# A change to a kernel

A Trainium2 kernel in raw Bass. Each change is traced through the code before it is run; then its result is given, and at the end why.

## The inputs

From the reference program:

~~~python
kernel_name = 'mk_seq_postln_d1_jaxref_r8_635b28'
~~~

The reference program's inputs, by name, type and shape:

~~~text
L0_attn_hidden_states: float32 [4, 256, 512]
L0_attn_in_proj_w: float32 [18560, 512]
L0_attn_conv_w: float32 [10240, 1, 4]
L0_attn_conv_b: float32 [10240]
L0_attn_dt_bias: float32 [128]
L0_attn_A_log: float32 [128]
L0_attn_D: float32 [128]
L0_attn_norm_w: float32 [8192]
L0_attn_out_proj_w: float32 [512, 8192]
L0_ffn_gate_wq: int32 [1376, 512]
L0_ffn_gate_scale: float32 [1376]
L0_ffn_up_wq: int32 [1376, 512]
L0_ffn_up_scale: float32 [1376]
L0_ffn_down_wq: int32 [512, 1376]
L0_ffn_down_scale: float32 [512]
~~~

## The kernel

This version passes the check below. Parts that the changes do not touch are left out, as marked.

~~~python
from contextlib import ExitStack
import numpy as np
import concourse.bass as bass
from concourse import mybir
P = 128
F32, F32R, I32 = mybir.dt.float32, mybir.dt.float32r, mybir.dt.int32
ALU = mybir.AluOpType
ACT = mybir.ActivationFunctionType
AX = mybir.AxisListType
BATCH, L, HID = 4, 256, 512
TOK = BATCH * L
NH, HD, NG, NST = 128, 64, 8, 128
# ... lines 13 to 15 left out
KC = HID // P
TT = TOK // P
NBLK = DIN // P
GB = NBLK // NG
HALF = TOK // 2
SC = L + P
FFN = 1376
FB = -(-FFN // P)
LATE = 8
# ... lines 25 to 29 left out
def build(nc, hid_t, hid_n, dt_pack, bc_pack, in_pack, out_pack, gu_pack, down_pack, ffn_scale,
# ... lines 31 to 33 left out
    with ExitStack() as ctx:
        def sb(name, shape, dt=F32):
            return ctx.enter_context(nc.sbuf_tensor(name, shape, dt))
        def sem(name):
            return ctx.enter_context(nc.semaphore(name))
        x_hi = sb("x_hi", [P, KC, TOK])
        x_lo = sb("x_lo", [P, KC, TOK])
# ... lines 41 to 43 left out
        wo_raw = sb("wo_raw", [P, 2, 514])
# ... lines 45 to 53 left out
        dt_relu, dt_e, dt_l, dt_t = (work[:, (3 + i) * TOK:(4 + i) * TOK] for i in range(4))
        yt_hi = sb("yt_hi", [P, 2, 4, P])
        yt_lo = sb("yt_lo", [P, 2, 4, P])
        acc = sb("acc", [P, TT, HID])
        x_raw = acc[:, :, :].rearrange("p a b -> p (a b)").rearrange("p (k t) -> p k t", k=KC)
# ... lines 59 to 62 left out
        xc = sb("xc", [P, 2, HALF])
# ... lines 64 to 66 left out
        dsc = sq[:, 0:HID // P, :].rearrange("p a b -> p (a b)")
# ... lines 68 to 70 left out
        ident = sb("ident", [P, P])
        ones = sb("ones", [P, 4])
        dtp = sb("dtp", [P, 2])
# ... lines 74 to 80 left out
        std_inv = sb("std_inv", [P, TT])
        fsc = sb("fsc", [P, 2, FB])
        ip = ctx.enter_context(nc.psum_tensor("ip", [P, 2, 512], F32))
        tr = ctx.enter_context(nc.psum_tensor("tr", [P, 2, 512], F32))
# ... lines 85 to 91 stand in the diff
        g_stored = [sem("g_stored_even"), sem("g_stored_odd")]
        cum_stored, out_stored = sem("cum_stored"), sem("out_stored")
        pool_const, stair_done, x_hi_done, x_lo_done = sem("pool_const"), sem("stair_done"), sem("x_hi_done"), sem("x_lo_done")
        w_hi_done, w_lo_done, prm_done = sem("w_hi_done"), sem("w_lo_done"), sem("prm_done")
        wo_scaled = sem("wo_scaled")
        wo_hi_done, wo_lo_done = sem("wo_hi_done"), sem("wo_lo_done")
        ip_done, ip_free = sem("ip_done"), sem("ip_free")
        dt_pool = sem("dt_pool")
        dt_act, dt_dve, dt_ready = sem("dt_act"), sem("dt_dve"), sem("dt_ready")
        tap0_done, conv_done, tanh_done, silu_done = sem("tap0_done"), sem("conv_done"), sem("tanh_done"), sem("silu_done")
        gtanh_done = sem("gtanh_done")
        g_mm, g_evac, g_masked = sem("g_mm"), sem("g_evac"), sem("g_masked")
        tr_done, tr_free = sem("tr_done"), sem("tr_free")
        exp_done, m_done, diag_done = sem("exp_done"), sem("m_done"), sem("diag_done")
        y_free, y_mul = sem("y_free"), sem("y_mul")
        yhi_done, ylo_done, yt_used = sem("yhi_done"), sem("ylo_done"), sem("yt_used")
        sq_done, red_done, ss_done, ms_done, inv_done = (sem(n) for n in ("sq_done", "red_done", "ss_done", "ms_done", "inv_done"))
        out_done, out_free = sem("out_done"), sem("out_free")
        stat_done, aggr_done, normed = sem("stat_done"), sem("aggr_done"), sem("normed")
        ln_var, ln_inv = sem("ln_var"), sem("ln_inv")
        fsc_done, dsc_in = sem("fsc_done"), sem("dsc_in")
# ... lines 113 to 120 stand in the diff
        def group_loop(engine):
            return nc.Fori(0, NG - 1, engines=bass.OrderedEngineSet([engine.engine]), hint_back_edge=True)
        def r(ap):
            return ap.bitcast(F32R)
        def bc_bank(j):
            return (ip if j < 2 else yp)[:, j % 2, :]
        def bc_act(par):
            return x_act if par else g_act
        def chunk_tile(c):
            return c // 2, 4 * (c % 2)
# ... lines 131 to 140 stand in the diff
            def raw_free(s):
                sp.wait_ge(w_lo_done, s - 1)
                sp.wait_ge(prm_done, s - 1)
            def load_bc(s, par):
                raw_free(s)
                sp.dma_start(w_raw[:, par, :], bc_pack[s - 1]).then_inc(raw_in[par], 16)
            def load_in(k, par):
                raw_free(k + 9)
                sp.dma_start(w_raw[:, par, 0:1029], in_pack[k]).then_inc(raw_in[par], 16)
            def store_g(g, par):
# ... lines 151 to 157 stand in the diff
                for par in range(2):
                    load_bc(pair * 2 + par, par)
                    store_g(pair * 2 + (par - 4), par)
            load_bc(8, 0)
            store_g(4, 0)
# ... lines 163 to 166 left out
            sp.dma_start(g_sb[:, :, :], g_scratch[0]).then_inc(g_in, 16)
            def load_out(k, par):
                sp.wait_ge(y_free, k * 2)
                sp.wait_ge(wo_lo_done, k * 2)
                sp.dma_start(wo_raw[:, par, :], out_pack[k]).then_inc(wo_in[par], 16)
            def load_cum(k, q):
                rows = cum_scratch.rearrange("q (k h) (b t) -> k q (h b) t", h=2, b=2)[k, q]
                to_rows = cum_i[:, q, :, :, :].rearrange("p h b c -> p (h b) c")
                for p in range(0, P, STAIR):
                    for to, of in ((p, p), (L + p, P + p)):
                        n = L - of
                        sp.dma_start(to_rows[p:p + STAIR, :, to:to + n],
                                     rows[:, of:L].unsqueeze(0).broadcast_to([STAIR, 4, n])).then_inc(cum_in[q], 16)
            sp.dma_start(wo_raw[:, 0, :], out_pack[0]).then_inc(wo_in[0], 16)
            sp.wait_ge(dt_dve, 11)
            sp.dma_start(cum_scratch.rearrange("q h t -> h q t"),
                         dt_e[:, :].rearrange("h (q t) -> h q t", q=2)).then_inc(cum_stored, 16)
# ... lines 184 to 188 left out
            for par in range(2):
                sp.wait_ge(g_stored[par], 16 * NG // 2)
# ... lines 191 to 198 left out
            with group_loop(sp) as g:
# ... lines 200 to 203 left out
                sp.dma_start(g_sb[:, :, :], g_scratch[g + 1]).then_inc(g_in, 16)
# ... lines 205 to 208 left out
            def load_gu(n, par):
                if isinstance(n, int) and n < 2:
# ... lines 211 to 213 left out
                sp.dma_start(w_raw[:, par, 0:1024].bitcast(I32), gu_pack[n]).then_inc(f_raw_in[par], 16)
            def load_down(n, par):
                if isinstance(n, int) and n == 0:
                    sp.wait_ge(wo_lo_done, 2 + 2 * NBLK)
                    sp.wait_ge(y_free, 2 + 2 * NBLK)
                    sp.wait_ge(wo_hi_done, NBLK)
                elif isinstance(n, int) and n == 1:
                    pass
                else:
                    sp.wait_ge(fd_lo, n - 1)
# ... lines 224 to 229 stand in the diff
                for par in range(2):
                    load_gu(pair * 2 + par, par)
                    load_down(pair * 2 + par, par)
# ... lines 233 to 240 stand in the diff
            with sp.Fori(0, TT) as t:
                store_out(t)
            sp.wait_ge(out_stored, 16 * TT)
        @block.gpsimd
        def _(pool):
# ... lines 246 to 248 left out
            def split_lo(s, par, cols, taps):
                if taps:
                    pool.wait_ge(ip_free, (s - 1) * 4 - 2)
                pool.wait_ge(w_hi_done, s + 1)
                pool.tensor_tensor(r(w_lo[:, par, 0:cols]), w_raw[:, par, 0:cols], w_hi[:, par, 0:cols],
                                   ALU.subtract).then_inc(w_lo_done, 1)
                if taps:
                    pool.tensor_scalar(prm[:, par, 0:taps], w_raw[:, par, 1024:1024 + taps], 0.5, None,
                                       ALU.mult).then_inc(prm_done, 1)
# ... lines 258 to 262 left out
            def mask_g(g, par):
                m = mask[:, :].rearrange("p (a c) -> p a c", a=3)
                for b in range(BATCH):
                    pool.wait_ge(g_evac, g * 4 + (b + 3))
                    o = g_stage[:, par, b, :].rearrange("p (a c) -> p a c", a=3)
                    pool.tensor_tensor(o, o, m, ALU.mult).then_inc(g_masked, 1)
            pool.wait_ge(w_hi_done, 1)
            pool.tensor_tensor(r(w_lo[:, 0, 0:HID]), w_raw[:, 0, 0:HID], w_hi[:, 0, 0:HID],
                               ALU.subtract).then_inc(w_lo_done, 1)
            pool.sem_inc(prm_done, 1)
            pool.sem_inc(wo_lo_done, 2)
            pool.sem_inc(y_mul, FIRST)
            pool.wait_ge(w_hi_done, 2)
            pool.tensor_tensor(r(w_lo[:, 1, :]), w_raw[:, 1, 0:1024], w_hi[:, 1, :], ALU.subtract).then_inc(w_lo_done, 1)
# ... lines 277 to 296 stand in the diff
            split_lo(10, 0, 1024, 5)
            mask_g(7, 1)
            def inverse_roots(g, final=False):
                for t in range(TT):
                    pool.wait_ge(ms_done, g * TT + (t + 2))
# ... lines 302 to 305 left out
            def gated(k, q, par, kk, g):
                o = slice(q * HALF, (q + 1) * HALF)
# ... lines 308 to 310 left out
                pool.tensor_tensor(y_sb[:, bass.ds(kk, 1), o], x_act[:, par, o].unsqueeze(1),
                                   g_act[:, par, o].unsqueeze(1), ALU.mult).then_inc(y_mul, 1)
            def one(k, par, kk, g, ahead=True):
                pool.wait_ge(wo_hi_done, k + 1)
                pool.tensor_tensor(r(wo_lo[:, bass.ds(kk, 1), :]), wo_raw[:, par, 0:HID].unsqueeze(1),
                                   wo_hi[:, bass.ds(kk, 1), :], ALU.subtract).then_inc(wo_lo_done, 2)
# ... lines 317 to 320 left out
            for par in range(2):
                pool.wait_ge(g_stored[par], 16 * NG // 2)
            with group_loop(pool) as g:
                with pool.Fori(0, GB // 2) as pair:
# ... lines 325 to 327 left out
            with pool.Fori(0, GB // 2 - 1) as pair:
                for par in range(2):
                    one(pair * 2 + ((NG - 1) * GB + par), par, pair * 2 + par, NG - 1)
            for par in range(2):
                one(NBLK - 2 + par, par, GB - 2 + par, NG - 1, ahead=False)
            inverse_roots(NG - 1, final=True)
            for n in range(TT, 2 * TT):
                inverse_std(n)
        @block.scalar
        def _(act):
            act.sem_inc(g_evac, 2)
# ... lines 339 to 354 stand in the diff
                act.activation(dt_e[:, q * HALF:(q + 1) * HALF], ip[:, q, :], ACT.Abs,
                               bias=dtp[:, 0:1]).then_inc(dt_act, 1)
            act.wait_ge(dt_act, 3)
            act.activation(dt_e[:, :], dt_e[:, :], ACT.Exp, scale=-1.0).then_inc(dt_act, 1)
            def tap0(seq, c, bank, buf, col, par):
                act.wait_ge(ip_done, seq + 1)
                act.wait_ge(silu_done, c + 1)
                act.activation(xc[:, buf, :], bank, ACT.Identity, bias=prm[:, par, col + 4:col + 5],
                               scale=prm[:, par, col + 3:col + 4]).then_inc(tap0_done, 1)
            def tanh(seq, buf, dst):
                act.wait_ge(ip_free, seq + 1)
                act.activation(dst, xc[:, buf, :], ACT.Tanh).then_inc(tanh_done, 1)
            def stage_g(g, par, b, first=False):
                act.wait_ge(g_mm, g * 4 + (b + 1))
                if b == 0 and not first:
                    act.wait_ge(g_stored[par], (g - par) * 8)
                act.copy(g_stage[:, par, b, :], df[:, b % 2, 0:SC]).then_inc(g_evac, 1)
            def conv_bc(s, par, stage=0):
                for j in range(1, 5):
                    if stage and 2 <= j < 4:
                        stage_g(s - 2, par, j - 2, first=(stage == 1))
                    if j < 4:
                        tap0(s * 4 + (j - 2), s * 4 + (j - 4), bc_bank(j), j % 2, 5 * (j // 2), par)
                    else:
                        act.wait_ge(prm_done, s + 2)
                        tap0(s * 4 + 2, s * 4, bc_bank(0), 0, 0, 1 - par)
                    i = j - 1
                    tanh(s * 4 + (i - 2), i % 2, bc_act(par)[:, i // 2, (i % 2) * HALF:(i % 2 + 1) * HALF])
                split_hi(s + 2, par)
                if stage:
                    stage_g(s - 2, par, 2)
                    stage_g(s - 2, par, 3)
# ... lines 387 to 390 left out
            act.wait_ge(dt_act, 4)
            act.activation(dt_l[:, :], dt_e[:, :], ACT.Ln, bias=ones[:, 0:1]).then_inc(dt_act, 1)
# ... lines 393 to 429 left out
            def one(k, par, kk, g, ahead=2, last=False):
# ... lines 431 to 441 left out
                act.copy(r(wo_hi[:, bass.ds(kk, 1), :]), wo_raw[:, par, 0:HID].unsqueeze(1)).then_inc(wo_hi_done, 1)
# ... lines 443 to 461 left out
            def burst(g, final=False):
                def square(t):
                    act.wait_ge(red_done, g * TT + (t + 1))
# ... lines 465 to 476 left out
            def gu_hi(n, par):
# ... lines 478 to 482 left out
                act.copy(r(w_hi[:, par, :]), w_raw[:, par, 0:1024].bitcast(I32)).then_inc(f_hi, 1)
            def turned_hi(t):
                act.wait_ge(xt_done, t + 1)
                act.copy(r(x_hi[:, :, t * P:(t + 1) * P]),
                         tr[:, t % 2, :].rearrange("p (k t) -> p k t", k=KC)).then_inc(xt_hi, 1)
            act.wait_ge(g_evac, 2 + NG * BATCH)
            act.wait_ge(tr_free, 4)
            act.wait_ge(stair_done, 6)
            with group_loop(act) as g:
                with act.Fori(0, GB // 2 - 1) as pair:
# ... lines 493 to 495 left out
                one(g * GB + (GB - 1), 1, GB - 1, g, last=True)
                burst(g)
            with act.Fori(0, GB // 2 - 1) as pair:
                for par in range(2):
                    one(pair * 2 + ((NG - 1) * GB + par), par, pair * 2 + par, NG - 1)
            one(NBLK - 2, 0, GB - 2, NG - 1, ahead=1)
# ... lines 502 to 509 stand in the diff
                act.copy(xc[:, 0, :], ip[:, 0, :]).then_inc(fg_evac, 1)
            turned_hi(TT - 2)
            gate_out(0, 0)
            turned_hi(TT - 1)
            act.wait_ge(out_done, NG * TT + 1)
# ... lines 515 to 517 left out
            with act.Fori(1, LATE // 2) as pair:
# ... lines 519 to 529 left out
            def h_split(t, c, par):
                nb = min(4, FB - 4 * c)
                if c == 1 and not (isinstance(t, int) and t == 0):
                    act.wait_ge(fo_done, t)
                elif c == 2 or not (isinstance(t, int) and t == 0):
                    act.wait_ge(h_used, t * 2 + c // 2)
                act.copy(r(yt_hi[:, par, 0:nb, :]), h_sb[:, 4 * c:4 * c + nb, bass.ts(t, P)]).then_inc(h_hi, 1)
            act.wait_ge(fh_done, 2 * LATE + 1)
            h_split(0, 0, 0)
            h_split(0, 1, 1)
            act.wait_ge(fu_done, 2 * FB - 1)
# ... lines 541 to 543 left out
            act.wait_ge(fh_done, 2 * FB + 1)
            h_split(0, 2, 0)
            down_hi(LATE + 2, 0, late_down(LATE + 2)[0])
            for c in range(3):
                h_split(1, c, (1 + c) % 2)
            with act.Fori(1, TT // 2) as pair:
# ... lines 550 to 552 left out
        def _(dve):
            dve.sem_inc(silu_done, 2)
            dve.sem_inc(m_done, 2)
            dve.sem_inc(y_free, 2)
            dve.sem_inc(out_free, 2)
            dve.sem_inc(ylo_done, FIRST)
# ... lines 559 to 571 stand in the diff
                dve.tensor_scalar(dt_relu[:, q * HALF:(q + 1) * HALF], ip[:, q, :], dtp[:, 0:1], 0.0,
                                  ALU.add, ALU.max).then_inc(ip_free, 1)
            def tap(c, s, bank, buf, col, par):
                o = xc[:, buf, :].rearrange("p (b t) -> p b t", b=2)
                i = bank.rearrange("p (b t) -> p b t", b=2)
# ... lines 577 to 580 left out
                dve.scalar_tensor_tensor(o[:, :, s:], i[:, :, :L - s], prm[:, par, col + 3 - s:col + 4 - s],
                                         o[:, :, s:], ALU.mult,
                                         ALU.add).then_inc(conv_done if s < TAPS - 1 else ip_free, 1)
            def silu(c, buf, dst):
                dve.wait_ge(tanh_done, c + 1)
# ... lines 586 to 598 stand in the diff
                        silu(s * 4 + (i - 4), i % 2, bc_act(par)[:, i // 2, (i % 2) * HALF:(i % 2 + 1) * HALF])
                    elif not first:
# ... lines 601 to 617 stand in the diff
            dve.wait_ge(pool_const, 2)
            for b in range(BATCH):
                dve.tensor_tensor_scan(dt_e[:, b * L:(b + 1) * L], scan_ones, dt_t[:, b * L:(b + 1) * L], 0.0,
                                       ALU.mult, ALU.add).then_inc(dt_dve, 1)
            conv_bc(8, 0)
            def x_tap(k, q, s, par):
                tap(k * 2 + (32 + q), s, ip[:, q, :], q, 0, 1 - par)
            def x_silu(k, q, par):
                silu(k * 2 + (32 + q), q, x_act[:, par, q * HALF:(q + 1) * HALF])
            def gate(k, q, par):
                dve.wait_ge(gtanh_done, k * 2 + (q + 1))
                o = g_act[:, par, q * HALF:(q + 1) * HALF]
                dve.scalar_tensor_tensor(o, o, 1.0, ip[:, q, :], ALU.add, ALU.mult).then_inc(ip_free, 1)
            def x_times_dt(k, q, par):
                dve.wait_ge(tr_done, k * 2 + (5 + q))
                o = xs[:, par, 4 * q:4 * q + 4, :].rearrange("p t (h d) -> p t h d", h=2)
                i = tr[:, q, :].rearrange("p (t h d) -> p t h d", t=4, h=2)
                d = dt_tok[:, 4 * q:4 * q + 4, bass.ds(k * 2, 2)].unsqueeze(3).broadcast_to([P, 4, 2, HD])
                dve.tensor_tensor(o, i, d, ALU.mult).then_inc(tr_free, 1)
            for q in range(2):
                dve.wait_ge(tr_done, q + 1)
                dve.tensor_copy(dt_tok[:, 4 * q:4 * q + 4, :],
                                tr[:, q, :].rearrange("p (t h) -> p t h", t=4)).then_inc(tr_free, 1)
            x_tap(0, 0, 1, 0)
# ... lines 642 to 661 stand in the diff
                    dve.wait_ge(diag_done, k * 4 + (b + 1))
                dve.wait_ge(exp_done, k * 8 + (u + 1))
                dve.scalar_tensor_tensor(m_sb[:, u % 4, :], df[:, u % 2, 0:SC], 1.0, g_sb[:, b, :],
                                         ALU.min, ALU.mult).then_inc(m_done, 1)
            def y_skip(k, q, par):
                x = x_act[:, par, q * HALF:(q + 1) * HALF]
                dve.wait_ge(diag_done, k * 4 + (2 * q + 4))
                dve.scalar_tensor_tensor(x, x, wo_raw[:, par, HID + 1:HID + 2], yp[:, q, :],
                                         ALU.mult, ALU.add).then_inc(y_free, 1)
            def one(k, par, g, ahead=True, last=False):
                nxt = 1 - par
                dve.wait_ge(g_in, g * 16 + 16)
# ... lines 674 to 702 left out
            def burst(g, final=False):
                def rest(c):
                    t, b0 = chunk_tile(c)
                    dve.wait_ge(yhi_done, g * (2 * TT) + (c + 1))
                    dve.tensor_tensor(r(yt_lo[:, c % 2, :, :]), y_sb[:, b0:b0 + 4, t * P:(t + 1) * P],
                                      yt_hi[:, c % 2, :, :], ALU.subtract).then_inc(ylo_done, 1)
                def sum_squares(t):
                    dve.wait_ge(sq_done, g * TT + (t + 1))
                    dve.wait_ge(ss_done, g * TT + (t + 1))
                    dve.tensor_reduce(red[:, :], sq[:, :, :].rearrange("p k t -> p t k"), AX.X,
                                      ALU.add).then_inc(red_done, 1)
# ... lines 714 to 724 left out
                for t in range(TT):
                    dve.wait_ge(ss_done, g * TT + (t + 2))
                    dve.tensor_scalar(ms[:, t:t + 1], yp[:, 0, SS + t:SS + t + 1], 1.0 / (GB * P), 4 * EPS,
                                      ALU.mult, ALU.add).then_inc(ms_done, 1)
# ... lines 729 to 733 left out
                    dve.scalar_tensor_tensor(acc[:, t, :], ip[:, t % 2, :], inv[:, t:t + 1], acc[:, t, :],
                                             ALU.mult, ALU.add).then_inc(out_free, 1)
                    if t + 1 < TT:
                        rest(2 * t + 3)
                    if final:
                        dve.wait_ge(out_free, (NG - 1) * TT + (t + 3))
# ... lines 740 to 743 left out
            def moments(n):
                t = n % TT
                dve.bn_stats(stats[:, t, :], acc[:, t, :]).then_inc(stat_done, 1)
# ... lines 747 to 749 left out
                dve.tensor_scalar(var[:, t:t + 1], mv[:, t, 1:2], EPS, None, ALU.add).then_inc(ln_var, 1)
            def normalize(n):
                t = n % TT
                dve.wait_ge(ln_inv, n + 1)
                dve.tensor_scalar(acc[:, t, :], acc[:, t, :], mv[:, t, 0:1], std_inv[:, t:t + 1], ALU.subtract,
                                  ALU.mult).then_inc(normed, 1)
            def turned_lo(t):
                dve.wait_ge(xt_hi, t + 1)
                o = slice(t * P, (t + 1) * P)
                dve.tensor_tensor(r(x_lo[:, :, o]), tr[:, t % 2, :].rearrange("p (k t) -> p k t", k=KC),
                                  x_hi[:, :, o], ALU.subtract).then_inc(xt_lo, 1)
            def gu_lo(n, par):
                dve.wait_ge(f_hi, n + 1)
                dve.tensor_tensor(r(w_lo[:, par, :]), w_raw[:, par, 0:1024].bitcast(I32), w_hi[:, par, :],
                                  ALU.subtract).then_inc(f_lo, 1)
            dve.wait_ge(acc_in, 16)
            with group_loop(dve) as g:
                with dve.Fori(0, GB // 2 - 1) as pair:
# ... lines 768 to 770 left out
                one(g * GB + (GB - 1), 1, g, last=True)
                burst(g)
            with dve.Fori(0, GB // 2 - 1) as pair:
                for par in range(2):
                    one(pair * 2 + ((NG - 1) * GB + par), par, NG - 1)
# ... lines 776 to 784 stand in the diff
            def times_up(n, q):
                dve.wait_ge(fg_evac, n * 2 + (q + 2))
                dve.wait_ge(fu_done, n * 2 + (q + 1))
# ... lines 788 to 795 stand in the diff
            dve.wait_ge(fsc_done, 1)
            times_up(0, 0)
            times_up(0, 1)
            with dve.Fori(1, LATE // 2) as pair:
# ... lines 800 to 810 stand in the diff
            def h_rest(t, c, par):
                nb = min(4, FB - 4 * c)
                dve.wait_ge(h_hi, t * 3 + (c + 1))
                dve.tensor_tensor(r(yt_lo[:, par, 0:nb, :]), h_sb[:, 4 * c:4 * c + nb, bass.ts(t, P)],
                                  yt_hi[:, par, 0:nb, :], ALU.subtract).then_inc(h_lo, 1)
            dve.wait_ge(fh_done, 2 * LATE + 1)
            h_rest(0, 0, 0)
            h_rest(0, 1, 1)
            down_lo(LATE, 0, *late_down(LATE)[::-1])
# ... lines 820 to 826 stand in the diff
                if t + 1 < TT:
# ... lines 828 to 841 stand in the diff
        def _(pe):
            pe.sem_inc(diag_done, 2)
            pe.sem_inc(out_done, FIRST)
            pe.sem_inc(yt_used, FIRST)
            pe.sem_inc(ss_done, FIRST)
            def project(par, part, q, bank):
                n = 0
                for c in range(KC):
                    at = part * HID + c * P
                    for w, x in ((w_hi, x_hi), (w_hi, x_lo), (w_lo, x_hi)):
                        last = pe.matmul(bank, r(w[:, par, at:at + P]), r(x[:, c, q * HALF:(q + 1) * HALF]),
                                         start=(n == 0), stop=(n == 3 * KC - 1))
                        n += 1
                return last
            def unit(s, par, j):
                if j == 0:
                    pe.wait_ge(w_lo_done, s + 1)
                pe.wait_ge(ip_free, s * 4 + (j - 3))
                project(par, j // 2, j % 2, ip[:, j % 2, :]).then_inc(ip_done, 1)
            def bc_unit(s, par, j):
                if j == 0:
                    pe.wait_ge(w_lo_done, s + 1)
                pe.wait_ge(ip_free, s * 4 + (j - 5))
                project(par, j // 2, j % 2, bc_bank(j)).then_inc(ip_done, 1)
# ... lines 866 to 877 stand in the diff
            pe.wait_ge(w_lo_done, 2)
            for j in range(4):
                if j < 2:
                    pe.wait_ge(ip_free, j + 1)
                project(1, j // 2, j % 2, bc_bank(j)).then_inc(ip_done, 1)
            def group_scores(g, par, b):
                if b == 0:
                    pe.wait_ge(silu_done, g * 4 + 6)
                pe.wait_ge(g_evac, g * 4 + (b + 1))
                bc = bc_act(1 - par)
                pe.matmul(df[:, b % 2, 0:L], bc[:, 0, b * L:b * L + P], bc[:, 1, b * L:(b + 1) * L],
                          start=True, stop=True)
                pe.matmul(df[:, b % 2, L:SC], bc[:, 0, b * L + P:(b + 1) * L], bc[:, 1, b * L + P:(b + 1) * L],
                          start=True, stop=True).then_inc(g_mm, 1)
            def step(g, par, of):
                of(g + 2, par, 0)
                of(g + 2, par, 1)
                group_scores(g, par, 0)
                of(g + 2, par, 2)
                group_scores(g, par, 1)
                of(g + 2, par, 3)
                group_scores(g, par, 2)
                group_scores(g, par, 3)
            with pe.Fori(0, NG // 2 - 1) as pair:
# ... lines 902 to 926 stand in the diff
            def scan(k, b, par):
                q, o = b // 2, (b % 2) * L
                if b % 2 == 0:
                    pe.wait_ge(tr_free, k * 2 + (5 + q))
                    pe.wait_ge(y_free, k * 2 + (q + 1))
                pe.wait_ge(m_done, k * 8 + (2 * b + 4))
                for j in range(2):
                    for h in range(2):
                        cols = slice(0, L) if j == 0 else slice(L, SC)
                        last = pe.matmul(yp[h * HD:(h + 1) * HD, q, o + j * P:o + L],
# ... lines 937 to 939 left out
                last.then_inc(diag_done, 1)
# ... lines 941 to 952 left out
            def turn_normed(t):
# ... lines 954 to 956 left out
                for c in range(KC):
                    last = pe.transpose(tr[:, t % 2, c * P:(c + 1) * P], acc[:, t, c * P:(c + 1) * P], ident[:, :])
                last.then_inc(xt_done, 1)
            def burst(g, read, final=False):
                pe.wait_ge(wo_lo_done, g * (2 * GB) + (2 * GB + 2))
                for c in range(2 * TT):
# ... lines 963 to 972 left out
                    if c % 2 == 1:
                        pe.wait_ge(red_done, g * TT + (t + 2))
# ... lines 975 to 978 left out
                    for i, n in parts:
# ... lines 980 to 982 left out
                        last = pe.matmul(ip[:, t % 2, :], r(y[:, c % 2, i, :]), r(w[:, b0 + i, :]),
                                         start=(c % 2 == 0 and (i, n) == (0, 0)), stop=(c % 2 == 1 and (i, n) == (3, 2)))
                    last.then_inc(yt_used if c % 2 == 0 else out_done, 1)
# ... lines 986 to 998 left out
            def gate_up(n, par):
                pe.wait_ge(f_lo, n + 1)
                for q in range(2):
                    pe.wait_ge(fg_evac, n * 2 + (q + 1))
                    project(par, 0, q, ip[:, 0, :]).then_inc(fg_done, 1)
                    pe.wait_ge(fh_done, n * 2 + (q + 1))
                    project(par, 1, q, ip[:, 1, :]).then_inc(fu_done, 1)
            pe.wait_ge(f_lo, 1)
            pe.wait_ge(xt_lo, TT // 2)
            pe.wait_ge(out_free, NG * TT + 1)
            project(0, 0, 0, ip[:, 0, :]).then_inc(fg_done, 1)
            turn_normed(TT - 1)
            pe.wait_ge(out_free, NG * TT + 2)
            project(0, 1, 0, ip[:, 1, :]).then_inc(fu_done, 1)
            pe.wait_ge(xt_lo, TT)
            pe.wait_ge(fg_evac, 2)
            project(0, 0, 1, ip[:, 0, :]).then_inc(fg_done, 1)
            pe.wait_ge(fh_done, 2)
            project(0, 1, 1, ip[:, 1, :]).then_inc(fu_done, 1)
            gate_up(1, 1)
            with pe.Fori(1, FB // 2) as pair:
# ... lines 1020 to 1026 stand in the diff
                    nb = min(4, FB - 4 * c)
                    par = (3 * half + c) % 2
                    pe.wait_ge(h_lo, t * 3 + (c + 1))
                    pe.wait_ge(fd_lo, LATE if c < 2 else FB)
                    for i in range(nb):
                        blk = 4 * c + i
                        for n in range(3):
                            y = yt_hi if n < 2 else yt_lo
                            w = (wo_lo if n == 1 else wo_hi)[:, blk, :] if blk < LATE else late_down(blk)[n % 2]
                            last = pe.matmul(ip[:, half, :], r(y[:, par, i, :]), r(w), start=(blk == 0 and n == 0),
                                             stop=(blk == FB - 1 and n == 2))
                    if c < 2:
                        last.then_inc(h_used, 1)
                last.then_inc(fo_done, 1)
# ... lines 1041 to 1043 left out
def kernel(**inputs):
# ... lines 1045 to 1057 left out
    dt_pack = _np.concatenate([w[2 * nb + 2 * NG], a["L0_attn_dt_bias"][:, None], a["L0_attn_A_log"][:, None]], 1)
# ... lines 1059 to 1090 left out
~~~

## The check

Each version is built for the chip and then run in the instruction-level simulator with its race detector on. The run must end, and the outputs must be finite and agree with the reference within bounds. A version can fail by a data race, a semaphore race, a deadlock, NaN or inf, wrong values, a read of memory that it has not written, or a refusal by the build. The simulator fills memory that was never written with NaN and refuses most reads of bytes that still belong to an earlier tile. The race detector takes semaphore waits and drains, with what follows from them, as order. Queue order serves between TensorE's matmuls and transposes, except in the row-tile case below; on another engine it does not order a compute instruction's write after an earlier compute instruction's read, whatever the distance. It also counts as data races, when nothing orders them, two engines on one PSUM bank and 32-partition quadrant, reads included; two matmuls from different row tiles of one tiling mode into one bank and quadrant; and two Pool instructions in which different Q7 cores both read or both write the same 16 partitions, the cores being counted from each operand's start partition. A wait on an engine's compute instruction covers its earlier compute instructions. Most reads of SBUF or PSUM bytes last written under another tensor's name are refused, padding included.

## Change 1, to the kernel above

~~~diff
--- before.py
+++ after.py
@@ -85,7 +85,8 @@
         df = ctx.enter_context(nc.psum_tensor("df", [P, 2, 512], F32))
         yp = ctx.enter_context(nc.psum_tensor("yp", [P, 2, 512], F32))
         SS = 448
-        x_in, c_in, acc_in, g_in = [sem(f"x_in{c}") for c in range(KC)], sem("c_in"), sem("acc_in"), sem("g_in")
+        x_in, c_in, acc_in, g_in = [[sem(f"x_in{c}_{q}") for q in range(2)] for c in range(KC)], sem("c_in"), sem("acc_in"), sem("g_in")
+        dtp_in = sem("dtp_in")
         raw_in = [sem("raw_in_even"), sem("raw_in_odd")]
         wo_in = [sem("wo_in_even"), sem("wo_in_odd")]
         cum_in = [sem("cum_in0"), sem("cum_in1")]
@@ -113,8 +114,9 @@
         xt_done, xt_hi, xt_lo = sem("xt_done"), sem("xt_hi"), sem("xt_lo")
         f_raw_in, fd_raw_in = [sem("f_raw_in_even"), sem("f_raw_in_odd")], [sem("fd_raw_in_even"), sem("fd_raw_in_odd")]
         f_hi, f_lo, fd_hi, fd_lo = sem("f_hi"), sem("f_lo"), sem("fd_hi"), sem("fd_lo")
+        fd_scaled = sem("fd_scaled")
         fg_done, fu_done, fg_evac, fh_done = sem("fg_done"), sem("fu_done"), sem("fg_evac"), sem("fh_done")
-        h_hi, h_lo, h_used, fo_done, fo_free, fo_step = (sem(n) for n in ("h_hi", "h_lo", "h_used", "fo_done", "fo_free", "fo_step"))
+        h_hi, h_lo, h_used, fo_done, fo_free = (sem(n) for n in ("h_hi", "h_lo", "h_used", "fo_done", "fo_free"))
         def late_down(n):
             return x_hi[:, n - LATE, 0:HID], x_lo[:, n - LATE, 0:HID]
         block = ctx.enter_context(nc.Block())
@@ -131,10 +133,13 @@
         @block.sync
         def _(sp):
             sp.dma_start(w_raw[:, 0, 0:HID], dt_pack[:, 0:HID]).then_inc(raw_in[0], 16)
-            for c in range(KC):
-                sp.dma_start(x_raw[:, c, :], hid_t[:, c, :]).then_inc(x_in[c], 16)
+            for q in range(2):
+                o = slice(q * HALF, (q + 1) * HALF)
+                for c in range(KC):
+                    sp.dma_start(x_raw[:, c, o], hid_t[:, c, o]).then_inc(x_in[c][q], 16)
+                if q == 0:
+                    sp.dma_start(dtp[:, :], dt_pack[:, HID:HID + 2]).then_inc(dtp_in, 16)
             sp.dma_start(w_raw[:, 1, :], bc_pack[0]).then_inc(raw_in[1], 16)
-            sp.dma_start(dtp[:, :], dt_pack[:, HID:HID + 2]).then_inc(c_in, 16)
             sp.dma_start(mask[:, :], causal).then_inc(c_in, 16)
             sp.dma_start(ident[:, :], ident_in).then_inc(c_in, 16)
             sp.dma_start(fsc[:, :, :], ffn_scale).then_inc(c_in, 16)
@@ -151,7 +156,7 @@
                 sp.wait_ge(g_masked, g * 4 + 4)
                 sp.dma_start(g_scratch[g], g_stage[:, par, :, :]).then_inc(g_stored[par], 16)
             load_bc(2, 0)
-            sp.wait_ge(x_lo_done, KC)
+            sp.wait_ge(x_lo_done, 2 * KC)
             sp.dma_start(acc[:, :, :], hid_n).then_inc(acc_in, 16)
             load_bc(3, 1)
             with sp.Fori(2, 4) as pair:
@@ -224,6 +229,8 @@
                 sp.dma_start(wo_raw[:, par, 0:HID].bitcast(I32), down_pack[n]).then_inc(fd_raw_in[par], 16)
             load_gu(0, 0)
             load_gu(1, 1)
+            sp.wait_ge(red_done, NG * TT + 1)
+            sp.dma_start(dsc, down_scale.broadcast_to([P, HID])).then_inc(dsc_in, 16)
             load_down(0, 0)
             load_down(1, 1)
             with sp.Fori(1, LATE // 2) as pair:
@@ -233,8 +240,6 @@
             for n in range(LATE, FB):
                 load_gu(n, n % 2)
                 load_down(n, n % 2)
-            sp.wait_ge(red_done, NG * TT + 1)
-            sp.dma_start(dsc, down_scale.broadcast_to([P, HID])).then_inc(dsc_in, 16)
             def store_out(t):
                 sp.wait_ge(normed, t + (TT + 1))
                 sp.dma_start(out[:, t, :], acc[:, t, :]).then_inc(out_stored, 16)
@@ -277,20 +282,25 @@
             pool.tensor_scalar(prm[:, 1, :], w_raw[:, 1, 1024:1034], 0.5, None, ALU.mult).then_inc(prm_done, 1)
             split_lo(2, 0, 1024, 10)
             split_lo(3, 1, 1024, 10)
+            pool.wait_ge(c_in, 16 * 3)
             mask_g(0, 0)
             split_lo(4, 0, 1024, 10)
+            mask_g(1, 1)
+            split_lo(5, 1, 1024, 10)
+            mask_g(2, 0)
+            split_lo(6, 0, 1024, 10)
             pool.wait_ge(dt_dve, 7)
             pool.tensor_tensor(dt_l[:, :], dt_l[:, :], dt_t[:, :], ALU.mult).then_inc(dt_pool, 1)
+            mask_g(3, 1)
+            split_lo(7, 1, 1024, 10)
             pool.wait_ge(dt_pool, 1)
             pool.tensor_tensor(dt_l[:, :], dt_l[:, :], dt_e[:, :], ALU.mult).then_inc(dt_pool, 1)
+            mask_g(4, 0)
+            split_lo(8, 0, 1024, 10)
             pool.wait_ge(dt_pool, 2)
             pool.tensor_tensor(dt_l[:, :], dt_l[:, :], dt_relu[:, :], ALU.add).then_inc(dt_ready, 1)
             pool.wait_ge(dt_ready, 1)
             pool.tensor_scalar(dt_t[:, :], dt_l[:, :], rate[:, 0:1], -1.0, ALU.mult, ALU.mult).then_inc(dt_pool, 1)
-            with pool.Fori(2, 4) as pair:
-                for par in range(2):
-                    mask_g(pair * 2 + (par - 3), 1 - par)
-                    split_lo(pair * 2 + (par + 1), 1 - par, 1024, 10)
             mask_g(5, 1)
             split_lo(9, 1, 1024, 5)
             mask_g(6, 0)
@@ -339,16 +349,18 @@
             act.sem_inc(fg_evac, FIRST)
             act.wait_ge(raw_in[0], 16)
             act.copy(r(w_hi[:, 0, 0:HID]), w_raw[:, 0, 0:HID]).then_inc(w_hi_done, 1)
-            for c in range(KC):
-                act.wait_ge(x_in[c], 16)
-                act.copy(r(x_hi[:, c, :]), x_raw[:, c, :]).then_inc(x_hi_done, 1)
+            for q in range(2):
+                o = slice(q * HALF, (q + 1) * HALF)
+                for c in range(KC):
+                    act.wait_ge(x_in[c][q], 16)
+                    act.copy(r(x_hi[:, c, o]), x_raw[:, c, o]).then_inc(x_hi_done, 1)
             def split_hi(s, par):
                 act.wait_ge(raw_in[par], (s - par) * 8 + 16)
                 act.wait_ge(ip_done, (s - 2) * 4 + 2)
                 act.copy(r(w_hi[:, par, :]), w_raw[:, par, 0:1024]).then_inc(w_hi_done, 1)
             act.wait_ge(raw_in[1], 16)
             act.copy(r(w_hi[:, 1, :]), w_raw[:, 1, 0:1024]).then_inc(w_hi_done, 1)
-            act.wait_ge(c_in, 16 * 4)
+            act.wait_ge(dtp_in, 16)
             act.activation(rate[:, :], dtp[:, 1:2], ACT.Exp).then_inc(dt_act, 1)
             for q in range(2):
                 act.wait_ge(ip_done, q + 1)
@@ -502,8 +514,11 @@
             one(NBLK - 1, 1, GB - 1, NG - 1, ahead=0, last=True)
             burst(NG - 1, final=True)
             def down_hi(n, par, dst):
-                act.wait_ge(fd_raw_in[par], (n - par) * 8 + 16)
-                act.copy(r(dst), wo_raw[:, par, 0:HID].bitcast(I32)).then_inc(fd_hi, 1)
+                act.wait_ge(fd_scaled, n + 1)
+                src = wo_raw[:, par, 0:HID]
+                if not isinstance(n, int):
+                    src = src.unsqueeze(1)
+                act.copy(r(dst), src).then_inc(fd_hi, 1)
             def gate_out(n, q):
                 act.wait_ge(fg_done, n * 2 + (q + 1))
                 act.wait_ge(fh_done, n * 2 + (q + 1))
@@ -559,13 +574,16 @@
             dve.sem_inc(ms_done, FIRST)
             dve.sem_inc(red_done, FIRST)
             dve.sem_inc(fh_done, FIRST)
+            dve.sem_inc(fo_free, 1)
             for p in range(STAIR, P, STAIR):
                 for o in (0, L):
                     dve.memset(cum_i[p:p + STAIR, :, :, :, o:o + p], MASKED).then_inc(stair_done, 1)
-            for c in range(KC):
-                dve.wait_ge(x_hi_done, c + 1)
-                dve.tensor_tensor(r(x_lo[:, c, :]), x_raw[:, c, :], x_hi[:, c, :], ALU.subtract).then_inc(x_lo_done, 1)
-            dve.wait_ge(c_in, 16 * 4)
+            for q in range(2):
+                o = slice(q * HALF, (q + 1) * HALF)
+                for c in range(KC):
+                    dve.wait_ge(x_hi_done, q * KC + c + 1)
+                    dve.tensor_tensor(r(x_lo[:, c, o]), x_raw[:, c, o], x_hi[:, c, o], ALU.subtract).then_inc(x_lo_done, 1)
+            dve.wait_ge(dtp_in, 16)
             for q in range(2):
                 dve.wait_ge(ip_done, q + 1)
                 dve.wait_ge(dt_act, q + 2)
@@ -586,13 +604,26 @@
                 dve.scalar_tensor_tensor(dst, dst, 1.0, xc[:, buf, :], ALU.add, ALU.mult).then_inc(silu_done, 1)
             def last_silu(s, par):
                 silu(s * 4 - 1, 1, bc_act(par)[:, 1, HALF:TOK])
-            def conv_bc(s, par, first=False, reciprocals=False):
+            def dt_one(j):
+                if j == 0:
+                    dve.wait_ge(dt_act, 4)
+                    dve.tensor_scalar(dt_t[:, :], dt_e[:, :], 1.0, 1.0, ALU.add, ALU.subtract).then_inc(dt_dve, 1)
+                elif j == 1:
+                    dve.wait_ge(dt_act, 5)
+                    dve.wait_ge(dt_dve, 1)
+                    dve.scalar_tensor_tensor(dt_l[:, :], dt_t[:, :], 0.0, dt_l[:, :], ALU.is_equal,
+                                             ALU.add).then_inc(dt_dve, 1)
+                elif j == 2:
+                    dve.wait_ge(dt_dve, 2)
+                    dve.scalar_tensor_tensor(dt_t[:, :], dt_t[:, :], 0.0, dt_t[:, :], ALU.is_equal,
+                                             ALU.add).then_inc(dt_dve, 1)
+            def reciprocal(j):
+                if j == 0:
+                    dve.wait_ge(dt_dve, 3)
+                o = dt_t[:, j * L:(j + 1) * L]
+                dve.reciprocal(o, o).then_inc(dt_dve, 1)
+            def conv_bc(s, par, first=False, ones_at=False, reciprocals=()):
                 for j in range(4):
-                    if reciprocals:
-                        if j == 0:
-                            dve.wait_ge(dt_dve, 3)
-                        o = dt_t[:, j * L:(j + 1) * L]
-                        dve.reciprocal(o, o).then_inc(dt_dve, 1)
                     tap(s * 4 + (j - 4), 1, bc_bank(j), j % 2, 5 * (j // 2), par)
                     if j >= 1:
                         i = j - 1
@@ -601,17 +632,16 @@
                         last_silu(s - 1, 1 - par)
                     for back in (2, 3):
                         tap(s * 4 + (j - 4), back, bc_bank(j), j % 2, 5 * (j // 2), par)
+                    if ones_at:
+                        dt_one(j)
+                    if j % 2 == 1 and reciprocals:
+                        reciprocal(reciprocals[j // 2])
             conv_bc(1, 1, first=True)
             conv_bc(2, 0)
-            dve.wait_ge(dt_act, 4)
-            dve.tensor_scalar(dt_t[:, :], dt_e[:, :], 1.0, 1.0, ALU.add, ALU.subtract).then_inc(dt_dve, 1)
-            dve.wait_ge(dt_act, 5)
-            dve.wait_ge(dt_dve, 1)
-            dve.scalar_tensor_tensor(dt_l[:, :], dt_t[:, :], 0.0, dt_l[:, :], ALU.is_equal, ALU.add).then_inc(dt_dve, 1)
-            dve.wait_ge(dt_dve, 2)
-            dve.scalar_tensor_tensor(dt_t[:, :], dt_t[:, :], 0.0, dt_t[:, :], ALU.is_equal, ALU.add).then_inc(dt_dve, 1)
-            conv_bc(3, 1, reciprocals=True)
-            with dve.Fori(2, 4) as pair:
+            conv_bc(3, 1, ones_at=True)
+            conv_bc(4, 0, reciprocals=(0, 1))
+            conv_bc(5, 1, reciprocals=(2, 3))
+            with dve.Fori(3, 4) as pair:
                 for par in range(2):
                     conv_bc(pair * 2 + par, par)
             dve.wait_ge(dt_pool, 3)
@@ -642,20 +672,20 @@
             last_silu(NG, 0)
             x_tap(0, 0, 2, 0)
             x_tap(0, 0, 3, 0)
-            x_tap(0, 1, 1, 0)
-            x_silu(0, 0, 0)
-            x_tap(0, 1, 2, 0)
-            x_tap(0, 1, 3, 0)
-            x_silu(0, 1, 0)
-            gate(0, 0, 0)
-            gate(0, 1, 0)
             for q in range(2):
                 dve.wait_ge(tr_done, q + 3)
                 dve.tensor_scalar(neg_cum_j[:, 4 * q:4 * q + 4, :], tr[:, q, :].rearrange("p (t h) -> p t h", t=4),
                                   -1.0, None, ALU.mult).then_inc(tr_free, 1)
+            x_tap(0, 1, 1, 0)
+            x_tap(0, 1, 2, 0)
+            x_tap(0, 1, 3, 0)
+            x_silu(0, 0, 0)
+            x_silu(0, 1, 0)
+            x_times_dt(0, 0, 0)
+            gate(0, 0, 0)
             dve.wait_ge(tr_free, 4)
-            x_times_dt(0, 0, 0)
             x_times_dt(0, 1, 0)
+            gate(0, 1, 0)
             def score(k, b, h):
                 u = 2 * b + h
                 if h == 0:
@@ -776,9 +806,13 @@
             one(NBLK - 2, 0, NG - 1)
             one(NBLK - 1, 1, NG - 1, ahead=False, last=True)
             burst(NG - 1, final=True)
+            def down_scaled(n, par):
+                dve.wait_ge(fd_raw_in[par], (n - par) * 8 + 16)
+                dve.tensor_tensor(wo_raw[:, par, 0:HID], wo_raw[:, par, 0:HID].bitcast(I32), dsc,
+                                  ALU.mult).then_inc(fd_scaled, 1)
             def down_lo(n, par, dst, hi):
                 dve.wait_ge(fd_hi, n + 1)
-                src = wo_raw[:, par, 0:HID].bitcast(I32)
+                src = wo_raw[:, par, 0:HID]
                 if not isinstance(n, int):
                     src = src.unsqueeze(1)
                 dve.tensor_tensor(r(dst), src, hi, ALU.subtract).then_inc(fd_lo, 1)
@@ -788,8 +822,12 @@
                 dve.scalar_tensor_tensor(h_sb[:, bass.ds(n, 1), q * HALF:(q + 1) * HALF], ip[:, 1, :].unsqueeze(1),
                                          fsc[:, 0, bass.ds(n, 1)], xc[:, 0, :].unsqueeze(1), ALU.mult,
                                          ALU.mult).then_inc(fh_done, 1)
+            dve.wait_ge(c_in, 16 * 3)
             dve.tensor_tensor(fsc[:, 0, :], fsc[:, 0, :], fsc[:, 1, :], ALU.mult).then_inc(fsc_done, 1)
             turned_lo(TT - 2)
+            dve.wait_ge(dsc_in, 16)
+            down_scaled(0, 0)
+            down_scaled(1, 1)
             turned_lo(TT - 1)
             down_lo(0, 0, wo_lo[:, 0, :], wo_hi[:, 0, :])
             down_lo(1, 1, wo_lo[:, 1, :], wo_hi[:, 1, :])
@@ -800,11 +838,14 @@
                 for par in range(2):
                     n = pair * 2 + par
                     gu_lo(n, par)
+                    down_scaled(n, par)
                     times_up(n - 1, 0)
                     down_lo(n, par, wo_lo[:, bass.ds(n, 1), :], wo_hi[:, bass.ds(n, 1), :])
                     times_up(n - 1, 1)
             for n in range(LATE, FB):
                 gu_lo(n, n % 2)
+                if n < LATE + 2:
+                    down_scaled(n, n % 2)
                 times_up(n - 1, 0)
                 times_up(n - 1, 1)
             times_up(FB - 1, 0)
@@ -820,7 +861,8 @@
             down_lo(LATE + 1, 1, *late_down(LATE + 1)[::-1])
             times_up(FB - 1, 1)
             dve.wait_ge(fh_done, 2 * FB + 1)
-            dve.sem_inc(fo_free, 2)
+            dve.sem_inc(fo_free, 1)
+            down_scaled(LATE + 2, 0)
             h_rest(0, 2, 0)
             down_lo(LATE + 2, 0, *late_down(LATE + 2)[::-1])
             for t in range(TT):
@@ -828,14 +870,10 @@
                     h_rest(t + 1, 0, (t + 1) % 2)
                     h_rest(t + 1, 1, t % 2)
                 dve.wait_ge(fo_done, t + 1)
-                if t == 0:
-                    dve.wait_ge(dsc_in, 16)
-                dve.tensor_tensor(xc[:, 0, :], ip[:, t % 2, :], dsc, ALU.mult).then_inc(fo_free, 1)
-                dve.wait_ge(fo_free, t + 3)
-                dve.tensor_tensor(acc[:, t, :], acc[:, t, :], xc[:, 0, :], ALU.add).then_inc(fo_step, 1)
+                dve.tensor_tensor(acc[:, t, :], acc[:, t, :], ip[:, t % 2, :], ALU.add).then_inc(fo_free, 1)
                 if t + 1 < TT:
                     h_rest(t + 1, 2, (t + 1) % 2)
-                dve.wait_ge(fo_step, t + 1)
+                dve.wait_ge(fo_free, t + 3)
                 moments(TT + t)
                 normalize(TT + t)
         @block.tensor
@@ -866,12 +904,12 @@
             for q in range(2):
                 for i, (w, x) in enumerate(((w_hi, x_hi), (w_lo, x_hi), (w_hi, x_lo))):
                     for c in range(KC):
-                        if q == 0 and i == 0:
-                            pe.wait_ge(x_hi_done, c + 1)
+                        if i == 0:
+                            pe.wait_ge(x_hi_done, q * KC + c + 1)
                         if q == 0 and i == 1 and c == 0:
                             pe.wait_ge(w_lo_done, 1)
-                        if q == 0 and i == 2:
-                            pe.wait_ge(x_lo_done, c + 1)
+                        if i == 2:
+                            pe.wait_ge(x_lo_done, q * KC + c + 1)
                         last = pe.matmul(ip[:, q, :], r(w[:, 0, c * P:(c + 1) * P]), r(x[:, c, q * HALF:(q + 1) * HALF]),
                                          start=(i == 0 and c == 0), stop=(i == 2 and c == KC - 1))
                 last.then_inc(ip_done, 1)
@@ -902,25 +940,32 @@
                 for par in range(2):
                     step(pair * 2 + par, par, bc_unit)
             step(NG - 2, 0, bc_unit)
-            pe.wait_ge(c_in, 16 * 4)
+            pe.wait_ge(c_in, 16 * 3)
             pe.wait_ge(dt_ready, 1)
             for q in range(2):
                 for t in range(4):
                     last = pe.transpose(tr[:, q, t * P:(t + 1) * P], dt_l[:, (4 * q + t) * P:(4 * q + t + 1) * P], ident[:, :])
                 last.then_inc(tr_done, 1)
-            step(NG - 1, 1, unit)
+            unit(NG + 1, 1, 0)
+            unit(NG + 1, 1, 1)
+            pe.wait_ge(dt_dve, 11)
+            for q in range(2):
+                pe.wait_ge(tr_free, q + 1)
+                for t in range(4):
+                    last = pe.transpose(tr[:, q, t * P:(t + 1) * P], dt_e[:, (4 * q + t) * P:(4 * q + t + 1) * P], ident[:, :])
+                last.then_inc(tr_done, 1)
+            group_scores(NG - 1, 1, 0)
+            unit(NG + 1, 1, 2)
+            group_scores(NG - 1, 1, 1)
+            unit(NG + 1, 1, 3)
+            group_scores(NG - 1, 1, 2)
+            group_scores(NG - 1, 1, 3)
             def turn(k, q, par):
                 pe.wait_ge(silu_done, k * 2 + (35 + q))
                 pe.wait_ge(tr_free, k * 2 + (3 + q))
                 for t in range(4):
                     last = pe.transpose(tr[:, q, t * P:(t + 1) * P], x_act[:, par, (4 * q + t) * P:(4 * q + t + 1) * P],
                                         ident[:, :])
-                last.then_inc(tr_done, 1)
-            pe.wait_ge(dt_dve, 11)
-            for q in range(2):
-                pe.wait_ge(tr_free, q + 1)
-                for t in range(4):
-                    last = pe.transpose(tr[:, q, t * P:(t + 1) * P], dt_e[:, (4 * q + t) * P:(4 * q + t + 1) * P], ident[:, :])
                 last.then_inc(tr_done, 1)
             turn(0, 0, 0)
             turn(0, 1, 0)
@@ -1020,7 +1065,7 @@
                 for par in range(2):
                     gate_up(pair * 2 + par, par)
             gate_up(FB - 1, 0)
-            pe.wait_ge(fh_done, 2 * FB + 1)
+            pe.wait_ge(fg_evac, 2 * FB + 1)
             def down(t, half):
                 pe.wait_ge(fo_free, t + 1)
                 for c in range(3):
~~~

### Trace

1. Hunks in order.
 - Semaphores: `x_in` becomes 4×2, `dtp_in` and `fd_scaled` are new, `fo_step` goes.
 - SP loads `x_raw` in halves, `dtp` earlier on `dtp_in`; `c_in` now has three DMAs. `acc` waits `x_lo_done` 8.
 - `dsc` load moves ahead of `load_down(0, 0)`.
 - Pool: `c_in` wait, loop unrolled, the softplus chain spread among masks and splits.
 - ACT: halves of `x_hi`; `dtp_in`; `down_hi` waits `fd_scaled`.
 - DVE: halves of `x_lo`; `dt_one` and `reciprocal` inside `conv_bc`; prologue reordered; `down_scaled` added; `fo_free` seeded; output add reads `ip` directly.
 - PE: per-half waits, `dt_e` transposes moved between units, `fg_evac` wait before `down`.

2. Halved inputs. ACT copies (q,c) after `x_in[c][q]` 16, one DMA per semaphore. `x_hi_done` ends at 8; DVE waits `q * KC + c + 1`, so 1..4 then 5..8. PE at q=1 waits 5..8 for both `x_hi_done` and `x_lo_done`. The second DMA into `x_raw`'s bytes (`acc`) waits `x_lo_done` 8, and each `x_lo` follows its `x_hi`, so both readers are finished. Closed.

3. Who still needs `c_in`? `dtp` readers (ACT `rate` and Abs bias, DVE relu) wait `dtp_in` 16. `mask` is read by Pool after `c_in` 48, `ident` by PE after 48, `fsc` by DVE after 48. Three DMAs give exactly 48, the full count the Trainium skill's DMA page asks for.

4. Counts of the dt chain. `dt_one` gives `dt_dve` 1, 2, 3 in `conv_bc(3)` at j=0,1,2. `reciprocals=(0, 1)` fires at j=1 and j=3 of conv 4, `(2, 3)` in conv 5: 7. The scans reach 11. The in-place write at j=2 waits `dt_dve` 2, which covers the earlier read; reciprocal 0 waits 3. Pool's `dt_dve` 7 matches.

5. Can Pool's new order lock? Pool reaches `dt_dve` 7 after `split_lo(6)`. Conv 5 on DVE needs `w_lo_done` 6 (split 5) and ACT's parameters for unit 5 (`prm_done` 6, split 5). Both precede. `split_lo(6)` waits `ip_free` 18 = 2 + 16, conv 4 complete, which needs nothing from Pool beyond split 5. `split_lo(8)` waits `ip_free` 26, conv 6 complete; `mask_g(4)` needs `stage_g(4)` in ACT's conv 6, whose j=4 parameters need `prm_done` 8, given by split 7 before it. DVE's `dt_pool` 3 comes after conv 7; Pool then needs nothing from conv 8. On SP, `load_bc(7)` follows `store_g(2)` and `load_bc(8)` follows `store_g(3)`; masks 2 and 3 precede splits 7 and 8. No cycle.

6. PE around the last group. `unit(9,1,0)` and `(9,1,1)` wait `ip_free` 33 and 34, conv 8 done. The `dt_e` transposes wait `dt_dve` 11 and `tr_free` 1, 2, from DVE copies that precede `x_tap(0, 0, 1, 0)`. `group_scores(7, 1, 0)` waits `silu_done` 34, from `last_silu(NG, 0)`, which needs only unit 0. DVE then waits `tr_done` 3, 4, already issued by PE before those scores. `unit(9,1,3)` waits `ip_free` 36, `x_tap(0, 1, 3, 0)`, which precedes the new waits. Closed.

7. `x_times_dt(0, 0, 0)` now stands before `dve.wait_ge(tr_free, 4)`. Is `dt_tok` still ordered on the same engine? The Trainium skill's VectorE page says its DRAIN does not make a same-engine read-after-write safe. The instruction waits `tr_done` 5, from `turn(0, 0, 0)`, which waited `tr_free` 3, the first `neg_cum_j` instruction. That completion covers the two earlier copies. Ordered. Its `tr` bank 0 was released by the same count.

8. Does that wait meet `gate(0, 0, 0)` in a circle? `turn` stands behind `group_scores(7, 1, 3)`, which needs `g_evac` 32, `stage_g(7)` b=1. The gate's tanh overwrites `g_act`, which those scores read, so the gate already followed them. `ip_free` and `tr_free` keep their increment orders. ACT's lines there are left out; no printed dependence closes a circle.

9. `dsc`. The wait `red_done` 65 is the final count with `FIRST` = 1 (the passing `fh_done` 2·11+1 fits that), so square and reduction have left `sq`. The declaration of `sq` is left out; later aliasing cannot be read. SP's wait needs nothing from `load_down`.

10. `down_scaled(n)`: n=0 waits `fd_raw_in[0]` 16; n=2 waits 32, and `load_down(2)` waits `fd_lo` 1, already given. n=7 waits `fd_raw_in[1]` 64; `load_down(7)` waits `fd_lo` 6. n=8 and 9 wait 80; their loads need `fd_lo` 7 and 8, both from the loop. n=10 waits 96; its load needs `fd_lo` 9, `down_lo(8)`, earlier on DVE. The reload of `wo_raw` waits `fd_lo`, after `fd_hi`, after `fd_scaled`, so all accesses are ordered. I32 times F32 in place, same bytes and shape, under its own name, in SBUF, is legal elementwise.

11. ACT's `down_hi(n)` now needs DVE past `gu_lo(n)`, which needs `gu_hi(n)`. The ACT loop body is left out, so whether `gu_hi` precedes `down_hi` there is not visible. The added `unsqueeze(1)` fits a `bass.ds` destination of shape [P,1,512], the form DVE uses; the ACT caller is also unprinted.

12. Values. Σ h·w·`dsc` per output column equals the old product after the sum, since `dsc` varies only with the column. The hi/lo split now carries a non-integer fp32 weight; its lo part holds the remainder of the hi rounding, as for the other weights.

13. `fo_free`: seed 1, then 2 after `fh_done` 23, then t+3 after add t. PE `down(0)` waits 1, `down(1)` waits 2 (bank 1 free after the last `times_up`), `down(2)` waits 3 (bank 0 read). Bank 0 at t=0 is covered by `fg_evac` 23 = 1 + 22, every gate copy finished. DVE may still read bank 1 then, a different bank, which the PSUM page allows. `fo_free` t+3 covers the add before `moments`. h blocks 8 to 10 are guarded by `h_lo` 3 and `fd_lo` 11. `h_split(0,2,0)` waits `h_used` 1, which `down(0)` can now give.

14. Weighing: no printed line leaves an access unordered or a count short. The riskiest new access is `dt_tok` in step 7, closed by `turn`'s `tr_free` wait. The remaining doubt is unprinted ACT ordering and the `sq` alias. The forecast is a pass.

Verdict before the run: it passes the check (chance of passing: 82 in 100).

### Result

The version passed the check.

## Why change 1 passed

A near version failed with a semaphore race:

~~~text
SemaphoreRace: Activation (I-1240) waits for semaphore $100 x_in0 >= 16, which can be met by SP (I-53) (incremented it to 16) and also by SP (I-58) (incremented it to 32): on hardware the wait may pass after either.
~~~

From that version to this one:

~~~diff
--- before.py
+++ after.py
@@ -86,5 +86,5 @@
         yp = ctx.enter_context(nc.psum_tensor("yp", [P, 2, 512], F32))
         SS = 448
-        x_in, c_in, acc_in, g_in = [sem(f"x_in{c}") for c in range(KC)], sem("c_in"), sem("acc_in"), sem("g_in")
+        x_in, c_in, acc_in, g_in = [[sem(f"x_in{c}_{q}") for q in range(2)] for c in range(KC)], sem("c_in"), sem("acc_in"), sem("g_in")
         dtp_in = sem("dtp_in")
         raw_in = [sem("raw_in_even"), sem("raw_in_odd")]
@@ -137,5 +137,5 @@
                 o = slice(q * HALF, (q + 1) * HALF)
                 for c in range(KC):
-                    sp.dma_start(x_raw[:, c, o], hid_t[:, c, o]).then_inc(x_in[c], 16)
+                    sp.dma_start(x_raw[:, c, o], hid_t[:, c, o]).then_inc(x_in[c][q], 16)
                 if q == 0:
                     sp.dma_start(dtp[:, :], dt_pack[:, HID:HID + 2]).then_inc(dtp_in, 16)
@@ -353,5 +353,5 @@
                 o = slice(q * HALF, (q + 1) * HALF)
                 for c in range(KC):
-                    act.wait_ge(x_in[c], 16 * (q + 1))
+                    act.wait_ge(x_in[c][q], 16)
                     act.copy(r(x_hi[:, c, o]), x_raw[:, c, o]).then_inc(x_hi_done, 1)
             def split_hi(s, par):
@@ -859,9 +859,9 @@
             h_rest(0, 1, 1)
             down_lo(LATE, 0, *late_down(LATE)[::-1])
-            down_scaled(LATE + 2, 0)
             down_lo(LATE + 1, 1, *late_down(LATE + 1)[::-1])
             times_up(FB - 1, 1)
             dve.wait_ge(fh_done, 2 * FB + 1)
             dve.sem_inc(fo_free, 1)
+            down_scaled(LATE + 2, 0)
             h_rest(0, 2, 0)
             down_lo(LATE + 2, 0, *late_down(LATE + 2)[::-1])
~~~

The halved input load is the easiest place to break. SP issues eight `x_raw` DMAs back to back, two for each `c`, with no wait between them. ACT starts `act.copy(r(x_hi[:, c, o]), x_raw[:, c, o])` when only its own half must have landed. The line that keeps this right is `act.wait_ge(x_in[c][q], 16)`, together with `.then_inc(x_in[c][q], 16)`. Each of the eight semaphores receives exactly one DMA, so 16 can come only from the half being read.

The near version put both halves on `x_in[c]` and waited for `16 * (q + 1)`. Its message names `x_in0 >= 16`, met by I-53 or by I-58. These are likely the q=0 and q=1 loads of c=0: four loads and the `dtp` load fill 53 to 57. The detector's rule, behind the message, is that where a `>=` wait counts a DMA's increment, an increment which the wait did not count must be ordered after the wait or after the increments that it counted; the q=1 load's increment is ordered after neither. The Trainium skill's DMA page gives the chip side: when two DMAs in flight share a semaphore, the later one's engine completions can fill the count before the earlier has landed.

`c_in` still collects three DMAs, but every printed wait on it asks for their full sum, 48, so no subset can meet it. Further on, the x_lo and PE waits count to 8, one per half.

The trace in hindsight. The forecast was right. Step 2 decided it: "one DMA per semaphore", with step 3 doing the same for the full sum 48 on `c_in`. It did not spell out what a shared semaphore would cost. Step 6 holds a false statement: "`x_tap(0, 1, 3, 0)`, which precedes the new waits". That tap follows the moved `tr_done` 3 and 4 waits; of the `tr_done` waits printed there it precedes only those for 5 and 6. No circle results, because PE issues the `dt_e` transposes before `unit(NG + 1, 1, 3)`. Steps 8, 9 and 11 rested partly on left-out lines (ACT's gate tanh, the declaration of `sq`, ACT's loop body). The result settles these doubts for the simulator only.

To carry over. When one DMA is split into pieces that are consumed separately while all are in flight, check that each piece has its own semaphore, or that every increment on the shared one that a wait does not count is ordered after that wait or after the increments it counts.
